# A change to a kernel

A Trainium2 kernel in raw Bass. Each change is traced through the code before it is run; then its result is given, and at the end why.

## The inputs

From the reference program:

~~~python
kernel_name = 'mk_seq_postln_d1_jaxref_r8_438e2a'
~~~

The reference program's inputs, by name, type and shape:

~~~text
L0_attn_x: float32 [4, 1024, 256]
L0_attn_wq: float32 [256, 256]
L0_attn_wk: float32 [256, 256]
L0_attn_wv: float32 [256, 256]
L0_attn_wo: float32 [256, 256]
L0_ffn_w_gate: int8 [256, 1024]
L0_ffn_w_up: int8 [256, 1024]
L0_ffn_w_down: int8 [1024, 256]
L0_ffn_s_gate: float32 [1024]
L0_ffn_s_up: float32 [1024]
L0_ffn_s_down: float32 [256]
~~~

## The kernel

This version passes the check below. Parts that the changes do not touch are left out, as marked.

~~~python
import concourse.bass as bass
from concourse import mybir
from contextlib import ExitStack
def build_attention_ffn_block(nc, x_nat, x_cols, w_qkv, w_out, rope_cos, rope_sin,
                              w_gate, w_up, w_down, s_gate, s_up, s_down, out):
    fp32, fp32r, bf16, i8 = mybir.dt.float32, mybir.dt.float32r, mybir.dt.bfloat16, mybir.dt.int8
    ALU, ACT, AX = mybir.AluOpType, mybir.ActivationFunctionType, mybir.AxisListType
    ds = bass.ds
    P = 128
    TOKENS, C = x_nat.shape
    BATCH = 4
    T = TOKENS // BATCH
    NH, HD = 16, 16
    HALF = HD // 2
    INTER = 4 * w_gate.shape[1]
    KC = C // P
    NB = 512
    CH = NB
    CHUNKS = TOKENS // CH
    TPC = CH // P
    G = 4
    GROUPS = BATCH * NH // G
    GPB = NH // G
    KT = T // P
    QC = T // CH
    PARTS = 3
    TERMS_Q, TERMS_K = (0, 0, 1, 0, 2, 1), (0, 1, 0, 2, 0, 1)
    NT = len(TERMS_Q)
    STACK = NT * HD
    SHIFT = STACK + PARTS
    SCALE = float(HD) ** -0.5
    OT = INTER // P
    EPS = 1e-5
    STEPS = 4 * KT
    BODIES = GROUPS // 2
    LEAD = 24
    MPC = G * TPC
# ... lines 38 to 43 stand in the diff
    row_sums = nc.dram_tensor("row_sums", [BATCH * NH, T], fp32).ap()
    row_rinv = nc.dram_tensor("row_rinv", [BATCH * NH, T], fp32).ap()
    ctx = ExitStack()
    with ctx:
        def sb_in(stack, name, shape, dt):
            return stack.enter_context(nc.sbuf_tensor(name, shape, dt))
# ... lines 50 to 54 left out
        wo_sb = sb("wo_sb", [P, KC, C], fp32)
        wg_sb = sb("wg_sb", [P, KC, INTER], fp32r)
        wu_sb = sb("wu_sb", [P, KC, INTER], fp32r)
        wd_sb = sb("wd_sb", [P, OT, C], fp32r)
        sg_sb = sb("sg_sb", [P, OT], fp32)
        su_sb = sb("su_sb", [P, OT], fp32)
        sd_sb = sb("sd_sb", [P, C], fp32)
        neg_half = sb("neg_half", [P, TPC], fp32)
        ident_f = sb("ident_f", [P, P], fp32)
        ident_b = sb("ident_b", [P, P], bf16)
        with ExitStack() as late:
            f_hi = [sb_in(late, f"f_hi{s}", [P, OT, CH], fp32r) for s in range(2)]
            f_lo = [sb_in(late, f"f_lo{s}", [P, OT, CH], fp32r) for s in range(2)]
        q_stack = [sb(f"q_stack{p}", [SHIFT, QC, G, CH], bf16) for p in range(2)]
        k_stack = [sb(f"k_stack{p}", [SHIFT, G, T], bf16) for p in range(2)]
        v_ones = [sb(f"v_ones{p}", [P, KT, G, 2 * HD], fp32) for p in range(2)]
        with ExitStack() as raw:
            w_raw = sb_in(raw, "w_raw", [P, KC, 8 * P], fp32)
            x_raw = sb_in(raw, "x_raw", [P, 2, KC, CH], fp32)
        probs = sb("probs", [P, 2, G, CH], fp32)
# ... lines 75 to 78 left out
        o_sb = sb("o_sb", [P, 2, CH], fp32)
        w8_sb = sb("w8_sb", [P, 3, KC * INTER // 4], mybir.dt.int32)
        with ExitStack() as p1:
            w_hi = sb_in(p1, "w_hi", [P, KC, 8 * P], fp32r)
            w_lo = sb_in(p1, "w_lo", [P, KC, 8 * P], fp32r)
            cos_sb = sb_in(p1, "cos_sb", [P, T], fp32)
            sin_sb = sb_in(p1, "sin_sb", [P, T], fp32)
            x_hi = [sb_in(p1, f"x_hi{s}", [P, KC, CH], fp32r) for s in range(2)]
            x_lo = [sb_in(p1, f"x_lo{s}", [P, KC, CH], fp32r) for s in range(2)]
            rope_a = sb_in(p1, "rope_a", [P, 2, CH], fp32)
            rope_r = sb_in(p1, "rope_r", [P, 2, CH], fp32)
            roped = sb_in(p1, "roped", [P, 2, CH], fp32)
            rest = sb_in(p1, "rest", [P, 4, CH], fp32)
            parts = sb_in(p1, "parts", [P, 4, PARTS, CH], bf16)
        sums_sb = sb("sums_sb", [P, BATCH, NH * T // P], fp32)
        y_in = sb("y_in", [P, KC, CH], fp32)
        r_in = sb("r_in", [P, KC, CH], fp32)
        x_in = sb("x_in", [P, TPC, C], fp32)
        y_n = sb("y_n", [P, KC, CH], fp32)
        res1 = sb("res1", [P, TPC, C], fp32)
        x1 = [sb(f"x1_{s}", [P, TPC, C], fp32) for s in range(2)]
        x1t_hi = [sb(f"x1t_hi{s}", [P, KC, CH], fp32r) for s in range(2)]
        x1t_lo = [sb(f"x1t_lo{s}", [P, KC, CH], fp32r) for s in range(2)]
        silu = sb("silu", [P, 2, CH], fp32)
        fused = sb("fused", [P, 2, CH], fp32)
        res2 = sb("res2", [P, TPC, C], fp32)
        out_sb = sb("out_sb", [P, TPC, C], fp32)
        st = sb("st", [P, 2, TPC, 6], fp32)
        ln_mean = sb("ln_mean", [P, 2, TPC], fp32)
        ln_diff = sb("ln_diff", [P, 2, TPC], fp32)
        ln_dev = sb("ln_dev", [P, 2, TPC], fp32)
        var_eps = sb("var_eps", [P, 2, TPC], fp32)
        rstd = sb("rstd", [P, 2, TPC], fp32)
        ps = ctx.enter_context(nc.psum_tensor("ps", [P, 8 * NB], fp32))
# ... lines 113 to 118 stand in the diff
        first_mx_t = bank[4 + 2 * ((FIRST_T + 1) % 2)].bitcast(bf16)
        mx_part = [mx_parts[:, k * MPC:(k + 1) * MPC] for k in range(PARTS)]
        down_ps = ps[:, 0:2 * NB]
        attn_ps = ps[:, 2 * NB:4 * NB]
        attn0_ps, x1t0_ps = mscore[0], mscore[1]
        g_ps, u_ps = [bank[4], bank[6]], [bank[5], bank[7]]
        w_loaded = [sem(f"w_loaded{n}") for n in range(3)]
        tables_loaded, ffn_loaded = sem("tables_loaded"), sem("ffn_loaded")
        x_loaded = [sem(f"x_loaded{s}") for s in range(2)]
        w_hi_done, w_lo_done = sem("w_hi_done"), sem("w_lo_done")
        x_hi_done, x_lo_done = sem("x_hi_done"), sem("x_lo_done")
# ... lines 130 to 146 left out
        mscore_free = [sem(f"mscore_free{k}") for k in range(2)]
# ... lines 148 to 150 left out
        exp_done = [sem(f"exp_done{k}") for k in range(2)]
# ... lines 152 to 156 left out
        y_loaded, x_in_loaded, y_normed = sem("y_loaded"), sem("x_in_loaded"), sem("y_normed")
        a_done, attn_read = sem("a_done"), sem("attn_read")
        ln_step = [sem(f"ln_step{k}") for k in range(2)]
        var_ready = [sem(f"var_ready{k}") for k in range(2)]
        rstd_ready = [sem(f"rstd_ready{k}") for k in range(2)]
# ... lines 162 to 169 left out
        d_done, down_read = sem("d_done"), sem("down_read")
        out_ready, out_stored = sem("out_ready"), sem("out_stored")
        START = 1
        from_start = [*proj_read[:2], *proj_read[4:6], *v_copied, *rest_done, *lo_done, *rope_added, *parts_stored,
                      score_full, pv_done, pv_free, *o_stored, *silu_done,
                      *fused_done, d_done, down_read, *f_lo_done, out_ready, out_stored]
        PARTS_STORE = 16
        STACK_LOAD = 16 * NT
# ... lines 178 to 185 stand in the diff
        def _(sp):
            def load_x(n, s):
                sp.dma_start(x_raw[:, s, :, :],
                             x_cols.rearrange("(k p) t -> p k t", p=P)[:, :, ds(n * CH, CH)])\
                  .then_inc(x_loaded[s], 16)
            def load_w(n):
# ... lines 192 to 200 left out
            for n, w in enumerate((w_gate, w_up)):
                sp.dma_start(w8_sb[:, n, :].rearrange("p (k o) -> p k o", k=KC),
# ... lines 203 to 208 left out
            sp.dma_start(sd_sb[:, :], s_down.unsqueeze(0).to_broadcast([P, C])).then_inc(ffn_loaded, 16)
            def load_k(g, p, terms=range(NT)):
                k_rows = k_parts[ds(g * G * HD, G * HD), :, :].rearrange("(h d) part t -> d part h t", d=HD)
                for n in terms:
                    sp.dma_start(k_stack[p][n * HD:(n + 1) * HD, :, :], k_rows[:, TERMS_K[n], :, :])\
                      .then_inc(k_loaded[p], 16)
            def load_q(g, p, qc, terms=range(NT)):
                q_rows = q_parts[ds(g * G * HD, G * HD), :, qc * CH:(qc + 1) * CH]\
# ... lines 217 to 220 left out
            def load_shift(c, rc):
                p, qc = (rc // QC) % 2, rc % QC
                sp.wait_ge(mx_copied, c + 1)
                sp.dma_start(q_stack[p][STACK:SHIFT, qc, :, :].rearrange("a h q -> a (h q)"), mx_rows[:, :])\
                  .then_inc(shift_loaded, 16)
            def phase1(i, last, load_first=False):
                for s in range(2):
                    n = 2 * i + s
                    if not last:
                        sp.wait_ge(x_loaded[0], 16)
                        sp.wait_ge(x_lo_done, n + 1)
# ... lines 232 to 236 left out
                    for a in (1, 0, 3, 2):
                        if last and s == 1 and a == 0:
                            load_shift(0, 0)
                        dst = (q_parts if a < 2 else k_parts)
                        rows = dst[ds(i * C, C), :, s * CH:(s + 1) * CH]\
                            .rearrange("(m j) part t -> j m part t", j=2)[a % 2]
                        sp.wait_ge(x_loaded[0], 16)
                        sp.wait_ge(lo_done[a], START + n + 1)
                        sp.dma_start(rows, parts[:, a, :, :]).then_inc(parts_stored[a], 16)
# ... lines 246 to 251 left out
            def store_o(i, k):
                c, p, qc = 4 * i + k, k % 2, k % QC
                g = 2 * i + k // QC
                sp.wait_ge(x_loaded[0], 16)
                sp.wait_ge(pv_free, START + c + 1)
                for h in range(G):
                    sp.dma_start(y_raw[ds(g * G * HD + h * HD, HD), qc * CH:(qc + 1) * CH],
                                 o_sb[2 * HD * h:2 * HD * h + HD, p, :]).then_inc(o_stored[p], 16)
                sp.dma_start(row_sums[ds(g * G, G), qc * CH:(qc + 1) * CH],
                             o_sb[HD:P:2 * HD, p, :]).then_inc(o_stored[p], 16)
            load_q(1, 1, 0)
            for a in range(4):
                sp.wait_ge(parts_stored[a], START + PARTS_STORE * CHUNKS)
# ... lines 265 to 273 left out
            def load_y(n):
                b, cols = n // 2, (n % 2) * CH
                for k in range(KC):
                    sp.dma_start(y_in[:, k, :], y_raw[ds(b * C + k * P, P), ds(cols, CH)])\
                      .then_inc(y_loaded, 16)
                    sp.dma_start(r_in[:, k, :],
                                 row_rinv[ds(b * NH + k * (P // HD), P // HD), ds(cols, CH)]
                                 .unsqueeze(1).to_broadcast([P // HD, HD, CH]))\
                      .then_inc(y_loaded, 16)
            def load_x_in(n):
# ... lines 284 to 289 stand in the diff
                load_k(2 * i + 1, 1)
                load_q(2 * i + 1, 1, 1)
                if last:
                    for p in range(2):
                        sp.wait_ge(o_stored[p], START + O_STORE * 3 * GPB)
                    load_sums(range(3))
                load_shift(4 * i + 1, 1)
                if last:
                    store_rinv(range(3))
                if not last:
                    sp.wait_ge(x_loaded[0], 16)
# ... lines 301 to 303 left out
                if last:
                    sp.wait_ge(rinv_stored[0], 16 * 3)
                    load_y(0)
                    load_x_in(0)
                load_shift(4 * i + 2, 2)
                if not last:
                    sp.wait_ge(x_loaded[0], 16)
                    sp.wait_ge(score_full, START + 2 * QC * EPC * i + QC * EPC)
                    load_k(2 * i + 2, 0)
                    load_q(2 * i + 2, 0, 1)
                store_o(i, 1)
                load_shift(4 * i + 3, 3)
                store_o(i, 2)
                if not last:
                    sp.wait_ge(x_loaded[0], 16)
# ... lines 319 to 336 stand in the diff
            store_rinv([BATCH - 1])
            sp.wait_ge(rinv_stored[1], 16)
            with sp.Fori(0, CHUNKS - 2) as n:
                load_next(n + 2)
        @block.tensor
        def _(pe):
            def max_scores(i, r, half):
                p, rg = (r // MPG) % 2, r % MPG
                qc, h, qt = rg // MPC, (rg % MPC) // TPC, rg % TPC
                if half == 0:
                    pe.wait_ge(mscore_free[r % 2], MPG * i + r // 2)
                ins = nc.tensor.matmul(mscore[r % 2][:, half * NB:(half + 1) * NB],
                                       q_stack[p][0:STACK, qc, h, qt * P:(qt + 1) * P],
                                       k_stack[p][0:STACK, h, half * NB:(half + 1) * NB],
                                       start=True, stop=True)
                if half == 1:
                    ins.then_inc(mscore_full, 1)
            def transpose_max(c, dst):
                pe.wait_ge(mx_split, c + 1)
                pe.wait_ge(mx_copied, c)
                nc.tensor.transpose(dst[:, 0:P], mx_parts[:, :], ident_b[:, :]).then_inc(mx_transposed, 1)
            def first_maxima(r):
# ... lines 359 to 364 left out
                for half in range(2):
                    max_scores(0, r, half)
                if r == FIRST_T:
                    pe.wait_ge(mscore_free[(r - 1) % 2], (r + 1) // 2)
                    transpose_max(0, first_mx_t)
            def phase1(i, maxima=(None, None)):
# ... lines 371 to 379 stand in the diff
                        else:
                            pe.wait_ge(proj_read[b - 4], START + n + 1)
                        w_x = ((w_hi, x_hi[s]), (w_hi, x_lo[s]), (w_lo, x_hi[s]))
                        passes = [(w, x, k) for w, x in w_x for k in range(KC)]
# ... lines 384 to 389 stand in the diff
                            for t in range(2):
                                tile = slice((2 * (b // 4) + t) * P, (2 * (b // 4) + t + 1) * P)
                                for m, (w, x, k) in enumerate(passes):
                                    ins = nc.tensor.matmul(p1_bank[b][:, t * C:(t + 1) * C], x[:, k, tile],
                                                           w[:, k, 6 * P:8 * P],
                                                           start=(m == 0), stop=(m == len(passes) - 1))
                        ins.then_inc(proj_done, 1)
                        if first is not None:
                            first_maxima(first + b)
            with pe.Fori(0, BATCH - 2) as i:
                phase1(i)
# ... lines 401 to 410 stand in the diff
                p, kt = (rt // (QC * KT)) % 2, rt % KT
                for k in range(2):
                    pe.wait_ge(exp_done[k], 2 * (t + 1))
                for h in range(G):
                    ins = nc.tensor.matmul(pv[2 * HD * h:2 * HD * (h + 1), :], v_ones[p][:, kt, h, :],
                                           probs[:, rt % 2, h, :], start=(kt == 0), stop=(kt == KT - 1),
                                           skip_group_check=True)
                ins.then_inc(pv_done, 1)
            for b in range(8):
                pe.wait_ge(proj_read[b], START + CHUNKS)
            pe.wait_ge(ones_done, 2)
            def attn_out(m, dst):
                pe.wait_ge(y_normed, m + 1)
                for t in range(TPC):
                    for k in range(KC):
                        ins = nc.tensor.matmul(dst[:, t * C:(t + 1) * C], y_n[:, k, t * P:(t + 1) * P],
                                               wo_sb[:, k, :], start=(k == 0), stop=(k == KC - 1))
                ins.then_inc(a_done, 1)
            def transpose_x1(m, s, dst):
                pe.wait_ge(x1_ready, m + 1)
                for k in range(KC):
                    for t in range(TPC):
                        ins = nc.tensor.transpose(dst[:, k * CH + t * P:k * CH + (t + 1) * P],
                                                  x1[s][:, t, k * P:(k + 1) * P], ident_f[:, :])
                ins.then_inc(b_done, 1)
            pe.wait_ge(shift_loaded, SHIFT_LOAD)
            for h in range(G):
                scores(0, 0, h)
            def phase2(i, last):
                for j in range(STEPS):
# ... lines 441 to 443 left out
                    if (j + 1) % KT == 0 and not (last and j == STEPS - 1):
                        pe.wait_ge(shift_loaded, SHIFT_LOAD * (4 * i + (j + 1) // KT + 1))
                    r = 2 * j + LEAD
                    ahead = not (last and r >= 2 * MPG)
                    behind = not (last and j == STEPS - 1)
                    if ahead and r % MPC == 0:
                        p, qc = (r // MPG) % 2, (r // MPC) % QC
                        if qc == 0:
                            pe.wait_ge(k_loaded[p], STACK_LOAD * (i + 1 + (r // MPG) // 2))
# ... lines 453 to 459 stand in the diff
                    if j % KT == 0:
                        pe.wait_ge(pv_free, START + 4 * i + j // KT)
                    if j % (QC * KT) == 0:
                        pe.wait_ge(v_ready, 2 * i + j // (QC * KT) + 1)
                    times_v(t, j)
                    if last and j == ATTN0_STEP:
                        for k in range(2):
                            pe.wait_ge(mscore_free[k], GROUPS * MPG // 2)
                        attn_out(0, attn0_ps)
                    if last and j == X1T0_STEP:
                        transpose_x1(0, 0, x1t0_ps)
                    if j % KT == 4 and not (last and j == STEPS - 4):
# ... lines 472 to 477 left out
            def gate_up(n, s, o):
                cols = slice(o * P, (o + 1) * P)
                g_free = lambda: pe.wait_ge(silu_done[o % 2], START + OT // 2 * n + o // 2)
                u_free = lambda: pe.wait_ge(fused_done[o % 2], START + OT // 2 * n + o // 2)
                def product(acc, w, high):
                    x = x1t_hi[s] if high else x1t_lo[s]
                    for k in range(KC):
                        ins = nc.tensor.matmul(acc, w[:, k, cols], x[:, k, :],
                                               start=(high and k == 0), stop=(not high and k == KC - 1))
# ... lines 487 to 503 left out
            def down(n, s, t):
                if t == 0:
                    pe.wait_ge(down_read, START + n)
                    pe.wait_ge(f_hi_done, OT * (n + 1))
                for o in range(OT):
                    nc.tensor.matmul(down_ps[:, t * C:(t + 1) * C], f_hi[s][:, o, t * P:(t + 1) * P],
                                     wd_sb[:, o, :], start=(o == 0), stop=False)
                if t == 0:
                    for k in range(2):
                        pe.wait_ge(f_lo_done[k], START + OT // 2 * (n + 1))
# ... lines 514 to 520 stand in the diff
            def phase3(n, s, left, first=False):
                if not first:
                    down(n, s, 0)
                if left > 0:
                    gate_up(n + 1, 1 - s, 2)
                if not first:
# ... lines 527 to 537 stand in the diff
                        gate_up(n + 1, 1 - s, o)
                if left > 1:
                    transpose_x1(n + 2, s, attn_ps)
                if left > 0:
                    gate_up(n + 1, 1 - s, 7)
                if left > 1:
                    gate_up(n + 2, s, 0)
                    gate_up(n + 2, s, 1)
            pe.wait_ge(pv_free, START + GROUPS * QC)
            pe.wait_ge(mx_copied, GROUPS * QC)
            for k in range(2):
                pe.wait_ge(exp_done[k], GROUPS * QC * EPC // 2)
            phase3(-1, 1, CHUNKS, True)
            with pe.Fori(0, CHUNKS // 2 - 1) as i:
                for s in range(2):
                    phase3(2 * i + s, s, 2)
            for s in range(2):
                phase3(CHUNKS - 2 + s, s, 1 - s)
        @block.scalar
        def _(act):
            def x_high(n, i, s):
                act.wait_ge(x_loaded[s], 16 * (i + 1))
                nc.scalar.activation(x_hi[s][:, :, :], x_raw[:, s, :, :], ACT.Copy).then_inc(x_hi_done, 1)
            x_high(0, 0, 0)
            for n in range(3):
                act.wait_ge(w_loaded[n], 16)
                nc.scalar.activation(w_hi[:, :, w_piece[n]], w_raw[:, :, w_piece[n]], ACT.Copy)\
                  .then_inc(w_hi_done, 1)
            x_high(1, 0, 1)
            def phase1(i, last):
                for s in range(2):
# ... lines 569 to 580 left out
                    def copy_v(v):
                        act.wait_ge(proj_done, 8 * n + 4 * (v + 1))
                        for t in range(2):
                            ins = nc.scalar.activation(
                                v_all[:, ds(i, 1), :, s * TPC + 2 * v + t, :].rearrange("p a g d -> p (a g) d"),
                                p1_bank[4 * v + 3][:, t * C:(t + 1) * C].rearrange("p (g d) -> p g d", g=GPB), ACT.Copy)
# ... lines 587 to 597 left out
                    copy_v(1)
                    high_rotated(1)
                    middle(2)
                    if not last:
                        act.wait_ge(proj_done, 8 * n + 8)
                        x_high(n + 2, i + 1, s)
# ... lines 604 to 613 stand in the diff
                nc.scalar.activation(x1t_hi[s][:, :, :], src.rearrange("p (k t) -> p k t", k=KC), ACT.Copy)\
                  .then_inc(x1t_hi_done, 1)
            exps(0, 0)
            def phase2(i, last):
                for j in range(STEPS):
# ... lines 619 to 625 stand in the diff
                        k = j // KT
                        act.wait_ge(pv_done, START + t + 1)
                        act.wait_ge(o_stored[k % 2], START + O_STORE * (2 * i + k // 2))
                        nc.scalar.activation(o_sb[:, k % 2, :], pv, ACT.Copy).then_inc(pv_free, 1)
            with act.Fori(0, BODIES - 1) as i:
                phase2(i, False)
            phase2(BODIES - 1, True)
            def silu_gate(n, o):
                act.wait_ge(g_full, OT * n + o + 1)
                act.wait_ge(fused_done[o % 2], START + OT // 2 * n + o // 2)
                nc.scalar.activation(silu[:, o % 2, :], g_ps[o % 2], ACT.Silu, scale=sg_sb[:, o:o + 1])\
# ... lines 637 to 640 left out
            def store_out(n):
                act.wait_ge(ffn_loaded, 16 * 7)
                act.wait_ge(out_ready, START + TPC * (n + 1))
                act.dma_start(out[ds(n * CH, CH), :].rearrange("(t p) c -> p t c", p=P), out_sb[:, :, :])\
                  .then_inc(out_stored, 16)
# ... lines 646 to 649 left out
            def phase3(n, s, left, first=False):
                if left > 0:
                    for o in (2, 3, 4):
                        silu_gate(n + 1, o)
                        fused_high(n + 1, 1 - s, o)
                    silu_gate(n + 1, 5)
                    silu_gate(n + 1, 6)
                    fused_high(n + 1, 1 - s, 5)
                if left > 1:
                    x1t_high(n + 2, s, attn_ps)
                if left > 0:
                    fused_high(n + 1, 1 - s, 6)
# ... lines 662 to 668 stand in the diff
                if not first:
                    store_out(n)
            phase3(-1, 1, CHUNKS, True)
# ... lines 672 to 680 stand in the diff
            for n in range(3):
                dve.wait_ge(w_hi_done, n + 1)
                nc.vector.tensor_tensor(w_lo[:, :, w_piece[n]], w_raw[:, :, w_piece[n]],
                                        w_hi[:, :, w_piece[n]].bitcast(fp32), ALU.subtract).then_inc(w_lo_done, 1)
                if n == 0:
                    nc.vector.memset(v_ones[0][:, :, :, :], 1.0).then_inc(ones_done, 1)
            dve.wait_ge(tables_loaded, 32)
            def row_max(i, r):
                dve.wait_ge(mscore_full, 2 * MPG * i + r + 1)
                nc.vector.tensor_reduce(out=mx[:, (r // MPC) % 2, r % MPC:r % MPC + 1], in_=mscore[r % 2],
                                        axis=AX.X, op=ALU.max).then_inc(mscore_free[r % 2], 1)
            def split_max(c, rc):
                m = mx[:, rc % 2, :]
                for k in range(2):
                    dve.wait_ge(mscore_free[k], MPC // 2 * (c + 1))
                nc.vector.tensor_scalar(mx_part[0], m, -1.0, None, ALU.mult).then_inc(mx_step, 1)
                dve.wait_ge(mx_step, 3 * c + 1)
                nc.vector.scalar_tensor_tensor(out=mx_rest[:, :], in0=m, scalar=-1.0, in1=mx_part[0],
                                               op0=ALU.mult, op1=ALU.subtract).then_inc(mx_step, 1)
# ... lines 700 to 702 left out
                nc.vector.tensor_tensor(mx_part[2], mx_rest[:, :], mx_part[1], ALU.subtract)\
                  .then_inc(mx_split, 1)
            def copy_rows(c, src):
                dve.wait_ge(mx_transposed, c + 1)
                dve.wait_ge(shift_loaded, SHIFT_LOAD * c)
                nc.vector.tensor_copy(mx_rows[:, :], src[0:PARTS * MPC, 0:P]).then_inc(mx_copied, 1)
            def phase1(i, maxima=(None, None)):
                for s in range(2):
                    n = 2 * i + s
                    cols = slice(s * CH, (s + 1) * CH)
                    def rope(side):
# ... lines 714 to 716 left out
                        nc.vector.tensor_tensor(rope_a[:, side, :], p1_bank[b], cos_sb[:, cols], ALU.mult)\
                          .then_inc(proj_read[b], 1)
                        nc.vector.tensor_tensor(rope_r[:, side, :], p1_bank[b + 1], sin_sb[:, cols], ALU.mult)\
                          .then_inc(proj_read[b + 1], 1)
                    def take_rest(a):
                        dve.wait_ge(hi_done[a], n + 1)
                        dve.wait_ge(lo_done[a], START + n)
                        src = p1_bank[4 * (a // 2) + 2] if a % 2 else roped[:, a // 2, :]
                        nc.vector.tensor_tensor(rest[:, a, :], src, parts[:, a, 0, :], ALU.subtract)\
# ... lines 726 to 756 left out
            def phase2(i, last):
                for j in range(STEPS):
                    for r in (2 * j + LEAD, 2 * j + LEAD + 1):
                        if not (last and r >= 2 * MPG):
                            row_max(i, r)
                    if not (last and j // KT == STEPS // KT - 1):
                        if j % KT == 3:
                            split_max(4 * i + j // KT + 1, j // KT + 1)
                        if j % KT == 4:
                            copy_rows(4 * i + j // KT + 1, mx_t)
                    if last and j in INVERT_STEPS:
                        invert(INVERT_STEPS.index(j))
# ... lines 769 to 794 stand in the diff
                        ins.then_inc(done, 1)
            def moments1(m, src=attn_ps):
                dve.wait_ge(a_done, m + 1)
                dve.wait_ge(x_in_loaded, 16 * (m + 1))
                nc.vector.tensor_tensor(res1[:, :, :], src.rearrange("p (t c) -> p t c", c=C), x_in[:, :, :],
                                        ALU.add).then_inc(attn_read, 1)
                dve.wait_ge(attn_read, m + 1)
# ... lines 802 to 808 stand in the diff
            def add_x1(m, s):
                dve.wait_ge(down_read, START + m + 1)
                nc.vector.tensor_tensor(res2[:, :, :], res2[:, :, :], x1[s][:, :, :], ALU.add)\
                  .then_inc(ln_step[1], 1)
            def moments2(m):
                dve.wait_ge(ln_step[1], 4 * m + 1)
                moments(m, 1, 1, 4, res2)
            def fuse(n, o):
# ... lines 817 to 819 left out
                nc.vector.scalar_tensor_tensor(out=fused[:, o % 2, :], in0=u_ps[o % 2], scalar=su_sb[:, o:o + 1],
                                               in1=silu[:, o % 2, :], op0=ALU.mult, op1=ALU.mult)\
                  .then_inc(fused_done[o % 2], 1)
            def x1t_low(m, s, src=attn_ps):
                dve.wait_ge(x1t_hi_done, m + 1)
                nc.vector.tensor_tensor(x1t_lo[s][:, :, :], src.rearrange("p (k t) -> p k t", k=KC),
                                        x1t_hi[s][:, :, :].bitcast(fp32), ALU.subtract).then_inc(x1t_ready, 1)
            dve.wait_ge(ffn_loaded, 16 * 7)
            moments1(0, attn0_ps)
            normalise(0, 0, res1, x1[0], x1_ready)
# ... lines 830 to 832 left out
            def phase3(n, s, left, first=False):
                if left > 0:
                    fuse(n + 1, 2)
                    fuse(n + 1, 3)
                if left > 1:
                    moments1(n + 2)
                if not first:
                    scale_down(n)
                if left > 0:
                    fuse(n + 1, 4)
                if not first:
                    add_x1(n, s)
                if left > 1:
                    dve.wait_ge(ln_step[1], 4 * n + 1) if not first else None
                    normalise(n + 2, 0, res1, x1[s], x1_ready)
                if left > 0:
                    fuse(n + 1, 5)
                    fuse(n + 1, 6)
                if left > 1:
                    x1t_low(n + 2, s)
                if left > 0:
                    fuse(n + 1, 7)
                if first:
                    invert(BATCH - 1)
                else:
                    moments2(n)
                if left > 1:
                    fuse(n + 2, 0)
                    fuse(n + 2, 1)
                if not first:
                    dve.wait_ge(out_stored, START + 16 * n)
                    normalise(n, 1, res2, out_sb, out_ready)
            phase3(-1, 1, CHUNKS, True)
# ... lines 866 to 873 stand in the diff
                pool.sem_inc(count, START)
            nc.gpsimd.memset(ident_f[:, :], 0.0).then_inc(ident0, 1)
            nc.gpsimd.memset(ident_b[:, :], 0.0).then_inc(ident0, 1)
            nc.gpsimd.memset(neg_half[:, :], -0.5).then_inc(ident0, 1)
            pool.wait_ge(ident0, 3)
            nc.gpsimd.affine_select(out=ident_f[:, :], in_=ident_f[:, :], compare_op=ALU.not_equal, fill=1.0,
                                    base=0, pattern=[[-1, P]], channel_multiplier=1).then_inc(consts_done, 1)
            nc.gpsimd.affine_select(out=ident_b[:, :], in_=ident_b[:, :], compare_op=ALU.not_equal, fill=1.0,
                                    base=0, pattern=[[-1, P]], channel_multiplier=1).then_inc(consts_done, 1)
            def x_low(n, s):
                pool.wait_ge(x_hi_done, n + 1)
# ... lines 885 to 891 stand in the diff
                    def add_rope(side):
                        pool.wait_ge(proj_read[4 * side], START + n + 1)
                        pool.wait_ge(proj_read[4 * side + 1], START + n + 1)
                        pool.wait_ge(rest_done[2 * side], START + n)
                        nc.gpsimd.tensor_tensor(roped[:, side, :], rope_a[:, side, :], rope_r[:, side, :],
                                                ALU.add).then_inc(rope_added[side], 1)
                    def low(a):
                        pool.wait_ge(mid_done[a], n + 1)
# ... lines 900 to 912 stand in the diff
            pool.wait_ge(lo_done[2], START + CHUNKS)
            def place_v(g, b, hg, p):
                nc.gpsimd.tensor_copy(
                    v_ones[p][:, :, :, 0:HD],
                    v_all[:, ds(b, 1), ds(hg, 1), :, :].rearrange("p a b k (h d) -> p (a b k) h d", d=HD))\
# ... lines 918 to 925 left out
            nc.gpsimd.memset(k_stack[1][STACK:SHIFT, :, :], 1.0).then_inc(ones_done, 1)
            pool.wait_ge(ones_done, 4)
            pool.wait_ge(ffn_loaded, 16 * 7)
            for w, n, k in ((wg_sb, 0, KC), (wu_sb, 1, KC), (wd_sb, 2, OT)):
                nc.gpsimd.tensor_copy(w[:, :, :], w8_sb[:, n, :].bitcast(i8).rearrange("p (k o) -> p k o", k=k))\
                  .then_inc(ffn_cast, 1)
            def phase2(i, last):
# ... lines 933 to 936 left out
                if not last:
# ... lines 938 to 945 left out
            def norm_y(m):
                pool.wait_ge(y_loaded, Y_LOAD * (m + 1))
                pool.wait_ge(a_done, m)
                nc.gpsimd.tensor_tensor(y_n[:, :, :], y_in[:, :, :], r_in[:, :, :], ALU.mult).then_inc(y_normed, 1)
            def root(m, k):
                pool.wait_ge(var_ready[k], m + 1)
                nc.gpsimd.tensor_tensor(rstd[:, k, :], var_eps[:, k, :], neg_half[:, :], ALU.pow)\
                  .then_inc(rstd_ready[k], 1)
            def fused_low(n, s, tiles):
                for o in tiles:
                    pool.wait_ge(f_hi_done, OT * n + o + 1)
                    nc.gpsimd.tensor_tensor(f_lo[s][:, o, :], fused[:, o % 2, :],
                                            f_hi[s][:, o, :].bitcast(fp32), ALU.subtract)\
# ... lines 959 to 962 left out
            def phase3(n, s, left, first=False):
                if left > 1:
                    norm_y(n + 2)
                if left > 0:
                    fused_low(n + 1, 1 - s, (2, 3))
                if left > 1:
                    root(n + 2, 0)
                if left > 0:
                    fused_low(n + 1, 1 - s, (4, 5, 6, 7))
                if not first:
                    root(n, 1)
                if left > 1:
                    fused_low(n + 2, s, (0, 1))
            phase3(-1, 1, CHUNKS, True)
# ... lines 977 to 984 stand in the diff
    from concourse import mybir
    from concourse.bass_utils import run_bass_kernel_spmd
    HEADS, HD, HALF, T = 16, 16, 8, 1024
    x = np.asarray(inputs["L0_attn_x"])
    B, _, C = x.shape
    x_nat = np.ascontiguousarray(x.reshape(B * T, C))
# ... lines 991 to 1021 left out
    out = nc.dram_tensor("out", (B * T, C), mybir.dt.float32, kind="ExternalOutput").ap()
    build_attention_ffn_block(nc, *args, out)
    r = run_bass_kernel_spmd(nc, [arrays], core_ids=[0])
    return r.results[0]["out"].reshape(B, T, C)
~~~

## The check

Each version is built for the chip and then run in the instruction-level simulator with its race detector on. The run must end, and the outputs must be finite and agree with the reference within bounds. A version can fail by a data race, a semaphore race, a deadlock, NaN or inf, wrong values, a read of memory that it has not written, or a refusal by the build. The simulator fills memory that was never written with NaN and refuses most reads of bytes that still belong to an earlier tile.

## Change 1, to the kernel above

~~~diff
--- before.py
+++ after.py
@@ -38,6 +38,8 @@
     MPG = QC * MPC
     EPC = KT * G
     FIRST_T = MPC + 2
+    INVERT_STEPS = (4, 5, 6)
+    ATTN0_STEP, X1T0_STEP = 22, 28
     q_parts = nc.dram_tensor("q_parts", [BATCH * C, PARTS, T], bf16).ap()
     k_parts = nc.dram_tensor("k_parts", [BATCH * C, PARTS, T], bf16).ap()
     y_raw = nc.dram_tensor("y_raw", [BATCH * C, T], fp32).ap()
@@ -113,6 +115,9 @@
         bank = [ps[:, b * NB:(b + 1) * NB] for b in range(8)]
         score = bank[0:2]
         mscore = [ps[:, 4 * NB:6 * NB], ps[:, 6 * NB:8 * NB]]
+        ROOMY = range(ATTN0_STEP, X1T0_STEP + 1)
+        def score_bank(rt, h, last):
+            return bank[(0, 1, 6, 7)[h]] if last and rt in ROOMY else score[h % 2]
         pv = bank[2]
         mx_t = bank[3].bitcast(bf16)
         p1_bank = [bank[b % 4] for b in range(8)]
@@ -178,8 +183,6 @@
         SHIFT_LOAD = 16
         O_STORE = 16 * (G + 1)
         Y_LOAD = 16 * (KC + KC)
-        INVERT_STEPS = (4, 5, 6)
-        ATTN0_STEP, X1T0_STEP = 22, 28
         w_piece = [slice(0, 3 * P), slice(6 * P, 8 * P), slice(3 * P, 6 * P)]
         block = ctx.enter_context(nc.Block())
         @block.sync
@@ -284,6 +287,13 @@
                 sp.dma_start(x_in[:, :, :],
                              x_nat[ds(n * CH, CH), :].rearrange("(t p) c -> p t c", p=P))\
                   .then_inc(x_in_loaded, 16)
+            def load_next(m):
+                sp.wait_ge(x_loaded[0], 16)
+                sp.wait_ge(y_normed, m)
+                load_y(m)
+                sp.wait_ge(x_loaded[0], 16)
+                sp.wait_ge(attn_read, m)
+                load_x_in(m)
             def phase2(i, last):
                 sp.wait_ge(x_loaded[0], 16)
                 sp.wait_ge(score_full, START + 2 * QC * EPC * i)
@@ -319,18 +329,12 @@
                     sp.wait_ge(score_full, START + 2 * QC * EPC * i + (QC + 1) * EPC)
                     load_q(2 * i + 3, 1, 0)
                     load_shift(4 * i + 4, 4)
+                else:
+                    load_next(1)
                 store_o(i, 3)
             with sp.Fori(0, BODIES - 1) as i:
                 phase2(i, False)
             phase2(BODIES - 1, True)
-            def load_next(m):
-                sp.wait_ge(x_loaded[0], 16)
-                sp.wait_ge(y_normed, m)
-                load_y(m)
-                sp.wait_ge(x_loaded[0], 16)
-                sp.wait_ge(attn_read, m)
-                load_x_in(m)
-            load_next(1)
             for p in range(2):
                 sp.wait_ge(o_stored[p], START + O_STORE * GROUPS)
             load_sums([BATCH - 1])
@@ -371,9 +375,10 @@
                 for s in range(2):
                     n = 2 * i + s
                     first = maxima[s]
-                    pe.wait_ge(x_lo_done, n + 1)
+                    pe.wait_ge(w_hi_done, 1)
+                    pe.wait_ge(x_hi_done, n + 1)
                     for b in range(8):
-                        if b in (0, 3, 4):
+                        if b in (3, 4):
                             pe.wait_ge(w_lo_done, (0, 3, 4).index(b) + 1)
                         if b < 4:
                             pe.wait_ge(proj_read[b + 4], START + n)
@@ -384,6 +389,10 @@
                         if b % 4 < 3:
                             cols = slice((3 * (b // 4) + b % 4) * P, (3 * (b // 4) + b % 4 + 1) * P)
                             for m, (w, x, k) in enumerate(passes):
+                                if b == 0 and m == KC:
+                                    pe.wait_ge(x_lo_done, n + 1)
+                                if b == 0 and m == 2 * KC:
+                                    pe.wait_ge(w_lo_done, 1)
                                 ins = nc.tensor.matmul(p1_bank[b], w[:, k, cols], x[:, k, :],
                                                        start=(m == 0), stop=(m == len(passes) - 1))
                         else:
@@ -401,10 +410,15 @@
             pe.wait_ge(consts_done, 2)
             phase1(BATCH - 2, (None, 0))
             phase1(BATCH - 1, (LEAD // 3, 2 * LEAD // 3))
-            def scores(t, rt, h):
+            def scores(t, rt, h, last=False):
                 p, qc, kt = (rt // (QC * KT)) % 2, (rt // KT) % QC, rt % KT
-                pe.wait_ge(exp_done[h % 2], 2 * t + h // 2)
-                nc.tensor.matmul(score[h % 2], k_stack[p][0:SHIFT, h, kt * P:(kt + 1) * P],
+                if last and rt == ROOMY[0] and h >= 2:
+                    pe.wait_ge(mscore_free[1], GROUPS * MPG // 2)
+                elif last and rt in ROOMY[1:]:
+                    pe.wait_ge(exp_done[h % 2], 2 * t + h // 2 - 1)
+                else:
+                    pe.wait_ge(exp_done[h % 2], 2 * t + h // 2)
+                nc.tensor.matmul(score_bank(rt, h, last), k_stack[p][0:SHIFT, h, kt * P:(kt + 1) * P],
                                  q_stack[p][0:SHIFT, qc, h, :],
                                  start=True, stop=True).then_inc(score_full, 1)
             def times_v(t, rt):
@@ -453,7 +467,7 @@
                         pe.wait_ge(q_loaded[p][qc], STACK_LOAD * (i + 1 + (r // MPG) // 2))
                     for h, halves in enumerate((((0, 0),), ((0, 1), (1, 0)), ((1, 1),), ())):
                         if behind:
-                            scores(t + 1, j + 1, h)
+                            scores(t + 1, j + 1, h, last)
                         if ahead:
                             for u, half in halves:
                                 max_scores(i, r + u, half)
@@ -514,7 +528,7 @@
                 for o in range(OT):
                     ins = nc.tensor.matmul(down_ps[:, t * C:(t + 1) * C], f_lo[s][:, o, t * P:(t + 1) * P],
                                            wd_sb[:, o, :], start=False, stop=(o == OT - 1))
-                if t == TPC - 1:
+                if t % 2 == 1:
                     ins.then_inc(d_done, 1)
             gate_up(0, 0, 0)
             gate_up(0, 0, 1)
@@ -527,11 +541,10 @@
                     down(n, s, 1)
                 if left > 0:
                     gate_up(n + 1, 1 - s, 3)
+                if left > 1:
+                    attn_out(n + 2, attn_ps)
                 if not first:
                     down(n, s, 2)
-                if left > 1:
-                    attn_out(n + 2, attn_ps)
-                if not first:
                     down(n, s, 3)
                 if left > 0:
                     for o in (4, 5, 6):
@@ -604,10 +617,10 @@
             with act.Fori(0, BATCH - 1) as i:
                 phase1(i, False)
             phase1(BATCH - 1, True)
-            def exps(t, rt):
+            def exps(t, rt, last=False):
                 for h in range(G):
                     act.wait_ge(score_full, START + G * t + h + 1)
-                    nc.scalar.activation(probs[:, rt % 2, h, :], score[h % 2], ACT.Exp, scale=SCALE)\
+                    nc.scalar.activation(probs[:, rt % 2, h, :], score_bank(rt, h, last), ACT.Exp, scale=SCALE)\
                       .then_inc(exp_done[h % 2], 1)
             def x1t_high(m, s, src):
                 act.wait_ge(b_done, m + 1)
@@ -619,7 +632,7 @@
                     t = STEPS * i + j
                     if not (last and j == STEPS - 1):
                         act.wait_ge(pv_done, START + t)
-                        exps(t + 1, j + 1)
+                        exps(t + 1, j + 1, last)
                     if last and j == X1T0_STEP + 1:
                         x1t_high(0, 0, x1t0_ps)
                     if j % KT == KT - 1:
@@ -662,7 +675,7 @@
                     silu_gate(n + 1, 7)
                     fused_high(n + 1, 1 - s, 7)
                 if left > 1:
-                    act.wait_ge(d_done, START + n + 1)
+                    act.wait_ge(d_done, START + 2 * (n + 1))
                     for o in (0, 1):
                         silu_gate(n + 2, o)
                         fused_high(n + 2, s, o)
@@ -672,9 +685,14 @@
             with act.Fori(0, CHUNKS // 2 - 1) as i:
                 for s in range(2):
                     phase3(2 * i + s, s, 2)
-            for s in range(2):
-                phase3(CHUNKS - 2 + s, s, 1 - s)
-            act.wait_ge(out_stored, START + 16 * CHUNKS)
+            phase3(CHUNKS - 2, 0, 1)
+            n = CHUNKS - 1
+            for half in range(2):
+                act.wait_ge(out_ready, START + TPC * n + 2 * (half + 1))
+                rows = slice(n * CH + 2 * P * half, n * CH + 2 * P * (half + 1))
+                act.dma_start(out[rows, :].rearrange("(t p) c -> p t c", p=P), out_sb[:, 2 * half:2 * half + 2, :])\
+                  .then_inc(out_stored, 16)
+            act.wait_ge(out_stored, START + 16 * (CHUNKS + 1))
         @block.vector
         def _(dve):
             nc.vector.memset(k_stack[0][STACK:SHIFT, :, :], 1.0).then_inc(ones_done, 1)
@@ -769,26 +787,26 @@
             with dve.Fori(0, BODIES - 1) as i:
                 phase2(i, False)
             phase2(BODIES - 1, True)
-            def moments(m, k, step, steps, src):
+            def moments(m, k, step, steps, src, tiles=slice(0, TPC)):
                 def stepped(ins, at):
                     ins.then_inc(ln_step[k], 1)
                     dve.wait_ge(ln_step[k], steps * m + step + at)
-                for t in range(TPC):
+                for t in range(TPC)[tiles]:
                     ins = nc.vector.bn_stats(st[:, k, t, :], src[:, t, :])
                 stepped(ins, 1)
-                mean_e, dev_e, mean_o, dev_o = (st[:, k, :, c] for c in (1, 2, 4, 5))
-                nc.vector.tensor_tensor(ln_mean[:, k, :], mean_e, mean_o, ALU.add)
-                nc.vector.tensor_tensor(ln_diff[:, k, :], mean_e, mean_o, ALU.subtract)
-                stepped(nc.vector.tensor_tensor(ln_dev[:, k, :], dev_e, dev_o, ALU.add), 2)
-                nc.vector.tensor_scalar(ln_mean[:, k, :], ln_mean[:, k, :], 0.5, None, ALU.mult)
-                nc.vector.tensor_scalar(ln_dev[:, k, :], ln_dev[:, k, :], 1.0 / C, EPS, ALU.mult, ALU.add)
-                stepped(nc.vector.scalar_tensor_tensor(out=ln_diff[:, k, :], in0=ln_diff[:, k, :], scalar=0.25,
-                                                       in1=ln_diff[:, k, :], op0=ALU.mult, op1=ALU.mult), 3)
-                nc.vector.tensor_tensor(var_eps[:, k, :], ln_dev[:, k, :], ln_diff[:, k, :], ALU.add)\
-                  .then_inc(var_ready[k], 1)
-            def normalise(m, k, src, dst, done):
+                mean_e, dev_e, mean_o, dev_o = (st[:, k, tiles, c] for c in (1, 2, 4, 5))
+                mean, diff, dev = (x[:, k, tiles] for x in (ln_mean, ln_diff, ln_dev))
+                nc.vector.tensor_tensor(mean, mean_e, mean_o, ALU.add)
+                nc.vector.tensor_tensor(diff, mean_e, mean_o, ALU.subtract)
+                stepped(nc.vector.tensor_tensor(dev, dev_e, dev_o, ALU.add), 2)
+                nc.vector.tensor_scalar(mean, mean, 0.5, None, ALU.mult)
+                nc.vector.tensor_scalar(dev, dev, 1.0 / C, EPS, ALU.mult, ALU.add)
+                stepped(nc.vector.scalar_tensor_tensor(out=diff, in0=diff, scalar=0.25, in1=diff,
+                                                       op0=ALU.mult, op1=ALU.mult), 3)
+                nc.vector.tensor_tensor(var_eps[:, k, tiles], dev, diff, ALU.add).then_inc(var_ready[k], 1)
+            def normalise(m, k, src, dst, done, tiles=slice(0, TPC)):
                 dve.wait_ge(rstd_ready[k], m + 1)
-                for t in range(TPC):
+                for t in range(TPC)[tiles]:
                     ins = nc.vector.tensor_scalar(dst[:, t, :], src[:, t, :], ln_mean[:, k, t:t + 1],
                                                   rstd[:, k, t:t + 1], ALU.subtract, ALU.mult)
                     if k == 1 or t == TPC - 1:
@@ -802,7 +820,7 @@
                 moments(m, 0, 0, 3, res1)
             def scale_down(m):
                 dve.wait_ge(out_ready, START + TPC * m)
-                dve.wait_ge(d_done, START + m + 1)
+                dve.wait_ge(d_done, START + 2 * (m + 1))
                 nc.vector.tensor_tensor(res2[:, :, :], down_ps.rearrange("p (t c) -> p t c", c=C),
                                         sd_sb[:, :].unsqueeze(1).to_broadcast([P, TPC, C]), ALU.mult)\
                   .then_inc(down_read, 1)
@@ -866,8 +884,24 @@
             with dve.Fori(0, CHUNKS // 2 - 1) as i:
                 for s in range(2):
                     phase3(2 * i + s, s, 2)
-            for s in range(2):
-                phase3(CHUNKS - 2 + s, s, 1 - s)
+            phase3(CHUNKS - 2, 0, 1)
+            n = CHUNKS - 1
+            dve.wait_ge(out_ready, START + TPC * n)
+            for half in range(2):
+                tiles = slice(2 * half, 2 * half + 2)
+                dve.wait_ge(d_done, START + 2 * n + half + 1)
+                nc.vector.tensor_tensor(res2[:, tiles, :],
+                                        down_ps[:, half * NB:(half + 1) * NB].rearrange("p (t c) -> p t c", c=C),
+                                        sd_sb[:, :].unsqueeze(1).to_broadcast([P, 2, C]), ALU.mult)\
+                  .then_inc(down_read, 1)
+                dve.wait_ge(down_read, START + n + half + 1)
+                nc.vector.tensor_tensor(res2[:, tiles, :], res2[:, tiles, :], x1[1][:, tiles, :], ALU.add)\
+                  .then_inc(ln_step[1], 1)
+                dve.wait_ge(ln_step[1], 4 * (n + half) + 1)
+                moments(n + half, 1, 1, 4, res2, tiles)
+                if half == 0:
+                    dve.wait_ge(out_stored, START + 16 * n)
+                normalise(n + half, 1, res2, out_sb, out_ready, tiles)
         @block.gpsimd
         def _(pool):
             for count in from_start:
@@ -885,7 +919,6 @@
                 nc.gpsimd.tensor_tensor(x_lo[s][:, :, :], x_raw[:, s, :, :], x_hi[s][:, :, :].bitcast(fp32),
                                         ALU.subtract).then_inc(x_lo_done, 1)
             x_low(0, 0)
-            x_low(1, 1)
             def phase1(i, last):
                 for s in range(2):
                     n = 2 * i + s
@@ -900,13 +933,13 @@
                         nc.gpsimd.tensor_tensor(parts[:, a, 2, :], rest[:, a, :], parts[:, a, 1, :],
                                                 ALU.subtract).then_inc(lo_done[a], 1)
                     add_rope(0)
+                    if not (last and s == 1):
+                        x_low(n + 1, 1 - s)
                     low(1)
                     low(0)
                     add_rope(1)
                     low(3)
                     low(2)
-                    if not last:
-                        x_low(n + 2, s)
             with pool.Fori(0, BATCH - 1) as i:
                 phase1(i, False)
             phase1(BATCH - 1, True)
@@ -977,8 +1010,12 @@
             with pool.Fori(0, CHUNKS // 2 - 1) as i:
                 for s in range(2):
                     phase3(2 * i + s, s, 2)
-            for s in range(2):
-                phase3(CHUNKS - 2 + s, s, 1 - s)
+            phase3(CHUNKS - 2, 0, 1)
+            for half in range(2):
+                pool.wait_ge(var_ready[1], CHUNKS + half)
+                tiles = slice(2 * half, 2 * half + 2)
+                nc.gpsimd.tensor_tensor(rstd[:, 1, tiles], var_eps[:, 1, tiles], neg_half[:, tiles], ALU.pow)\
+                  .then_inc(rstd_ready[1], 1)
 def kernel(**inputs):
     import numpy as np
     import concourse.bacc as bacc
~~~

### Trace

1. The diff, in order.
 - Constants move up.
 - `score_bank` sends the last body's steps `ROOMY` (22..28) to banks 0, 1, 6, 7.
 - `load_next` is defined earlier, and `load_next(1)` runs in the last SP `phase2` before `store_o(i, 3)`.
 - PE `phase1` waits on `w_hi_done` and `x_hi_done`, and defers `x_lo_done` and `w_lo_done`.
 - `scores` gains `last` and new waits.
 - `d_done` rises twice per chunk.
 - `attn_out` moves before `down(n, s, 2)`.
 - `exps` uses `score_bank`; ACT's `d_done` threshold doubles.
 - ACT, DVE and Pool tails split chunk 7 into halves.
 - `moments` and `normalise` take `tiles`.
 - Pool's `x_low(n + 1, 1 - s)` moves into chunk n.

2. Sizes: TOKENS 4096, C 256, KC 2, CHUNKS 8, TPC 4, MPC 16, MPG 32, GROUPS 16, STEPS 32, BODIES 8, OT 8.

3. Are banks 6 and 7 free at rt=22? `mscore[1]` is those banks. In the last body `ahead` ends at r=64, so the last maxima are issued at j=19. Scores for rt=22 are issued at j=21; h=2 and h=3 wait `mscore_free[1]` >= 16*32/2 = 256. The 512 row maxima split evenly, so 256 is the final DVE read. Closed. h=0,1 take the else branch, 2t, meaning both even or odd exps of rt=21 are done, so banks 0 and 1 are free.

4. Middle, rt=23..28: h=0 waits `exp_done[0]` >= 2t-1, which is h=0 of step t-1 (2(t-1)+1). h=2 waits 2t, which is h=2 of t-1, the last reader of bank 6. h=1 and h=3 match on `exp_done[1]`. Exit, rt=29: `score[h % 2]` again; h=0 waits 2t, h=2 waits 2t+1, the earlier exp of the same bank. The ACT side calls `score_bank(rt, h, last)` with the same rt and `last`, so reader and writer agree.

5. Does `transpose_x1(0, 0, x1t0_ps)` at j=28 hit rt=28's scores in banks 6, 7? It follows `times_v(t, 28)`, which waits both `exp_done[k]` >= 2(t+1), so those reads have ended. rt=29 sits in banks 0, 1. `attn0_ps` is banks 4, 5, disjoint from the roomy set. The Trainium skill's PSUM page makes bank and quadrant the unit of collision; no pair shares one unordered here.

6. `load_next(1)` before `store_o(7, 3)`: can SP stall others? It needs `y_normed` 1 and `attn_read` 1. `attn_read` comes from `moments1(0, attn0_ps)` after DVE's `phase2`, whose last printed work is row maxima at j=19. That needs `a_done` 1 from PE at j=22, which needs y(0) and x_in(0), issued earlier by SP. `load_shift(4*i+3, 3)`, which PE wants at j=23, is already issued. ACT's `o_sb` write for k=3 waits only for the k=1 store, issued earlier. So no cycle.
 Overwrites: `y_in` and `r_in` after `y_normed` 1, `x_in` after `attn_read` 1. Chunk 1 is batch 0, whose `row_rinv` stores SP has waited for (`rinv_stored[0]` 48).

7. PE phase1: passes are (w_hi, x_hi) m=0,1; (w_hi, x_lo) m=2,3; (w_lo, x_hi) m=4,5. For b=0 the waits fall at m=2 and m=4, exactly at first use. `w_hi_done` 1 covers piece 0, columns 0..3P, used by b=0..2. b=3 waits `w_lo_done` 2 (columns 6P..8P), b=4 waits 3; each implies the same `w_hi` piece since DVE waited for it. `x_hi_done` n+1 covers x_hi. Closed.

8. Pool `x_low(n+1, 1-s)` in chunk n overwrites `x_lo[1-s]`, last read in chunk n-1. It waits `x_hi_done` n+2; that increment belongs to `x_high(n+1)`, which ACT issues after `proj_done` 8n. So chunk n-1's matmuls are complete. n=0: x_lo[1] is unused before. Last: n=6 does x_low(7), n=7 none; eight in all.
 Deadlock? Before it, `add_rope(0)` needs `proj_read` of chunk n and `rest_done` of chunk n-1, neither needing x_lo of n+1. SP's wait `x_lo_done` n+1 at chunk n is met in Pool's chunk n-1, and at n=0 by `x_low(0, 0)`. `x_raw` reload still follows x_low. The SP load lines are left out, but their printed wait is unchanged in meaning.

9. `d_done`: increments at t=1 and t=3, 16 over eight chunks. ACT waits START+2(n+1) (n=-1: START), `scale_down` START+2(m+1); both mean the chunk's end. The printed code shows no other waiter.

10. `attn_out(n+2)` earlier: attn_ps is banks 2, 3. Its previous occupant, transpose n+1, was read by `x1t_high` and `x1t_low`; PE has already run `gate_up(n+1, ...)`, which consumes x1t_lo. The gate_up wait lines are left out, but the move stays behind the same gate_up calls. DVE's `moments1(n+2)` precedes `scale_down(n)`, so no wait turns round.

11. Tail, DVE n=7. `out_ready` START+28: seven chunks of four. half 0: `d_done` >= START+15, after t=1; half 1: START+16. half 0 reads bank 0 (columns 0..511) while PE may write t=2,3 in bank 1 (512..1023): separate banks. `down_read`: seven earlier, then START+8 and START+9. `ln_step[1]`: 28 before; the add makes 29 = 4*7+1, moments wait 30, 31, 32; half 1 adds 33 = 4*8+1, then 34..36. `var_ready[1]` reaches 8 and 9; Pool waits CHUNKS+half = 8, 9. `rstd_ready[1]` 8, 9 match m+1.

12. Same-engine reads: the Trainium skill's VectorE page warns that a DVE read after write needs a semaphore. In half 0, res2 write → wait `down_read`; add → wait `ln_step`; bn_stats → stepped 1; mean, diff, dev → stepped 2; the scalings → stepped 3. The mean update precedes stepped 3 on the queue and the Pool round trip precedes its use. Half 1 uses tiles 2..3, disjoint from half 0's slices of `st`, `res2`, `rstd`. Slices `st[:, k, tiles, c]` are [P,2], matching `mean`.

13. Output: `normalise` increments `out_ready` twice per half, and ACT waits START+30 and START+32. `out_sb` is rewritten after `out_stored` START+112, seven full stores with no eighth yet issued. Final wait START+144 = (7+2)*16. Row slices 3584..3839 and 3840..4095 fit `out_sb[:, 0:2]` and `[:, 2:4]`. The dropped `ffn_loaded` wait was met in earlier store_outs on ACT.

14. Names: `n`, `half`, `tiles`, `rows` are locals; inner functions take n as a parameter or set it. Pool's `pow` on SBUF slices keeps its operands' shapes equal.

15. The riskiest new access is the score write into banks 6 and 7; `mscore_free[1]` 256, the 2t-1 waits and `times_v`'s exp waits close it. All counts agree, and no fault was found. The forecast is a pass.

Verdict before the run: it passes the check (chance of passing: 90 in 100).

### Result

The version passed the check.

## Why change 1 passed

A near version failed with a data race:

~~~text
RaceCondition: Single-core race (core 0)
READ(w_hi) without proper synchronization with prior op WRITE(w_hi) which is Activation instruction #2, but this READ is only synchronized with Activation instructions through #1.
Prior Instruction I-3440 : ACT Activation wait:S[w_loaded0]>=16 out=[dt.float32r@w_hi_set:[[2048, 128], [1024, 2], [1, 384]]] in=[dt.float32@w_raw_set:[[2048, 128], [1024, 2], [1, 384]], 0, 1, 0] func=ActivationFunctionType.Copy  update:S[w_hi_done]++1
[cut]
~~~

From that version to this one:

~~~diff
--- before.py
+++ after.py
@@ -376,4 +376,5 @@
                     n = 2 * i + s
                     first = maxima[s]
+                    pe.wait_ge(w_hi_done, 1)
                     pe.wait_ge(x_hi_done, n + 1)
                     for b in range(8):
~~~

The easiest place to break was PE's first projection. Before the change, `pe.wait_ge(w_lo_done, ...)` with value 1 stood ahead of b=0. DVE issues that increment only after `dve.wait_ge(w_hi_done, n + 1)`, so it also carried the fact that piece 0 of `w_hi` was written. The change postpones it to `m == 2 * KC`, the first pass over `w_lo`. The passes at m=0..3 already read `w_hi`.

`pe.wait_ge(x_hi_done, n + 1)` does not replace it. ACT issues `x_high(0, 0, 0)` first and the copy into `w_hi[:, :, w_piece[0]]` second, so `x_hi_done` 1 proves only the first activation. The near version's message says this: the write is "Activation instruction #2", the read is "only synchronized with Activation instructions through #1", and the prior op covers 384 columns (3P), waits on `w_loaded0` and updates `w_hi_done`. The message cuts off the reader's id; the b=0 matmul of chunk 0 is the likely one.

The single differing line, `pe.wait_ge(w_hi_done, 1)`, orders piece 0 before b=0..2. Banks b=3 and b=4 keep `w_lo_done` 2 and 3, which carry pieces 1 and 2. The rule, from the message and the code, is that a reader on another engine must wait on something that proves the write it reads complete, such as the write's own increment or one from an engine that had waited for it. The chip was not run.

The trace in hindsight. The forecast was right. Step 7 decided it: `w_hi_done` 1 covers piece 0, and the later pieces come through `w_lo_done`. Step 15 instead ranked the score writes to banks 6 and 7 as riskiest; their counts hold on recount.

False words. Step 6, "whose last printed work is row maxima at j=19": `copy_rows` runs at j=20. Step 6, "waits only for the k=1 store": ACT also waits `pv_done` at `START + t + 1`. Step 9, "The printed code shows no other waiter": the DVE tail waits `START + 2 * n + half + 1`, as step 11 itself uses. Step 6, "which needs y(0) and x_in(0)": `a_done` needs no x_in(0); it is `moments1` that waits `x_in_loaded`. Step 10, "Its previous occupant, transpose n+1": this fails at n=-1, where transpose 0 went to `x1t0_ps` and banks 2 and 3 last held `pv` and `mx_t`; PE's waits on `pv_free` and `mx_copied` cover that case, and there the call does not move.

Steps 6, 8 and 10 rested partly on left-out lines: the early `norm_y` calls, the `x_raw` reload and the `gate_up` waits. The pass settles those for the simulator.

To carry over. When a wait is postponed to the first use of its own buffer, list what else it carried transitively, here `w_hi` through `w_lo_done`, and check that a remaining wait covers each of those writes, directly or transitively.
